# A change to a kernel

A Trainium2 kernel in raw Bass. Each change is traced through the code before it is run; then its result is given, and at the end why.

## The inputs

From the reference program:

~~~python
kernel_name = 'mk_gnn_preln_d2_gnn_r8_07b3c5'
~~~

The reference program's inputs, by name, type and shape:

~~~text
x: float32 [12500, 64]
src: int32 [400000]
dst: int32 [400000]
edge_attr_32: float32 [400000, 32]
edge_weight: float32 [400000]
L1_gnn_Wf: float32 [160, 64]
L1_gnn_bf: float32 [64]
L1_gnn_Ws: float32 [160, 64]
L1_gnn_bs: float32 [64]
L1_gnn_Wm: float32 [64, 64]
L1_gnn_bm: float32 [64]
~~~

## The kernel

This version passes the check below. Parts that the changes do not touch are left out, as marked.

~~~python
from contextlib import ExitStack
import concourse.bass as bass
from concourse import mybir
P = 128
F32 = mybir.dt.float32
BF16 = mybir.dt.bfloat16
I32 = mybir.dt.int32
ALU = mybir.AluOpType
ACT = mybir.ActivationFunctionType
AX = mybir.AxisListType
DVE_ENGINE = mybir.EngineType.DVE
SP_ENGINE = mybir.EngineType.SP
POOL_ENGINE = mybir.EngineType.Pool
ACT_ENGINE = mybir.EngineType.Activation
HOPS = 3
GROUP = 5
GROUPS_IN_BODY = 5
SLOTS = 3
CONV_BODY = 10
BATCH = 7
BY_ACT = 3
EARLY = 2
EPS = 1e-5
def build(nc, x, src_t, dst_t, dst_rows, w_t, attr_t, w_f, w_s, b_f, b_s, w_m, b_m, out):
    NODES, FEAT = x.shape
    TILES = src_t.shape[1]
    EDIM = attr_t.shape[0]
    BODY = GROUP * GROUPS_IN_BODY
    ROUNDS = TILES // BODY
    GROUPS = TILES // GROUP
    NT = -(-NODES // P)
    NT_FULL = NODES // P
    NREST = NODES - NT_FULL * P
    NBATCH = NT // BATCH
    RT = -(-(NODES + P) // (P * BATCH)) * BATCH
    RBATCH = RT // BATCH
    RANKS = RT * P
    F2 = 2 * FEAT
    HALVES = [(0, NT // 2), (NT // 2, NT)]
    chunks = [(a, min(a + 512, TILES)) for a in range(0, TILES, 512)]
    assert dst_t.shape[0] == P and TILES % BODY == 0 and NT % BATCH == 0 and FEAT == 64
    CREDIT = BODY
    CONV_ROUNDS = (GROUPS - 1) // CONV_BODY
    TAIL = range(1, GROUPS - CONV_ROUNDS * CONV_BODY)
    assert CONV_BODY % GROUPS_IN_BODY == 0 and CONV_BODY % 2 == 0
    ctx = ExitStack()
    with ctx:
        def sb(name, shape, dt=F32):
            return ctx.enter_context(nc.sbuf_tensor(name, shape, dt))
        def sem(name):
            return ctx.enter_context(nc.semaphore(name))
        def dram(name, shape, dt=F32):
            return nc.dram_tensor(name, shape, dt, kind="Internal").ap()
        h_table = dram("h_table", (NT * P, FEAT))
        src_table = dram("src_table", (NT * P, F2))
        dst_by_rank = dram("dst_by_rank", (RANKS, 3 * F2), BF16)
        base_dram = dram("base_dram", (TILES, 1))
        rel_rows = dram("rel_rows", (1, TILES * P), BF16)
# ... lines 59 to 66 left out
        first_dst = sb("first_dst", [P, TILES])
        gathered = sb("gathered", [P, BODY, F2])
        idx = sb("idx", [P, BODY], I32)
        msg = sb("msg", [P, SLOTS, GROUP, FEAT + 1])
        pick = sb("pick", [P, GROUPS_IN_BODY, GROUP, P])
        iota = sb("iota", [P, P])
# ... lines 73 to 82 left out
        node_idx = sb("node_idx", [P, 2, BATCH], I32)
        w_src = sb("w_src", [FEAT, F2])
        w_dst = sb("w_dst", [FEAT + 1, F2])
        w_edge = sb("w_edge", [P, F2])
        w_out = sb("w_out", [FEAT + 1, FEAT])
        BP = BATCH * P
        scratch = sb("scratch", [P, 4 * BP])
        flat = gathered[:, :, :].rearrange("p j c -> p (j c)")
        def batch_of(memory, n):
            return memory[:, n * BP:(n + 1) * BP].rearrange("p (m c) -> p m c", m=BATCH)
# ... lines 93 to 102 left out
        Q_WIN = 2 * GROUP * 3 * F2 // 2
        rest = w[:, Q_WIN:Q_WIN + BP].rearrange("p (m c) -> p m c", m=BATCH)
        G1 = GROUP * P
        in_group = scratch[:, 0:4 * G1].rearrange("p (n j c) -> p n j c", n=4, j=GROUP)
        e, lg = in_group[:, 2], in_group[:, 3]
        pick_t = scratch[:, 4 * G1:5 * G1].bitcast(BF16).rearrange("p (s j c) -> p s j c", s=2, j=GROUP)
        rows = first_dst[:, 2 * BATCH * FEAT + 3 * BP // 2:2 * BATCH * FEAT + 3 * BP // 2 + G1].bitcast(BF16).rearrange(
            "p (s e) -> p s e", s=2)
        TROWS = -(-TILES // P)
# ... lines 112 to 117 left out
        psum = ctx.enter_context(nc.psum_tensor("psum", [P, 8 * 512], F32))
# ... lines 119 to 121 left out
        iota_conv = psum[:, 1536:1536 + P]
        ps_z = [psum[:, a:a + G1].rearrange("p (j c) -> p j c", j=GROUP) for a in (2048, 3072)]
        ps_rows = psum[:, 0:TROWS * P].rearrange("p (c e) -> p c e", c=TROWS)
        ps_a = [psum[:, a:a + BP].rearrange("p (m c) -> p m c", m=BATCH) for a in (0, 1024)]
# ... lines 126 to 130 left out
        ROW = 96
# ... lines 132 to 167 left out
        first_stored = sem("first_stored")
        first_loaded = sem("first_loaded")
        regs_ready = sem("regs_ready")
        idx_ready = sem("idx_ready")
        gather_done = [sem(f"gather_done_{j}") for j in range(BODY)]
        slot_free = sem("slot_free")
        pick_ready = sem("pick_ready")
        sums_ready = sem("sums_ready")
        sums_added = sem("sums_added")
        staged_by_pool = sem("staged_by_pool")
        staged_by_act = sem("staged_by_act")
        acc_zero = sem("acc_zero")
        turn_done = sem("turn_done")
        turn_copied = sem("turn_copied")
        spread_ready = sem("spread_ready")
        batch_done = sem("batch_done")
        batch_kept = sem("batch_kept")
        residual_done = sem("residual_done")
        node_stored = sem("node_stored")
        node_loaded = sem("node_loaded")
        nodes_ready = sem("nodes_ready")
        node_idx_ready = sem("node_idx_ready")
        node_rows = [[sem(f"node_rows_{s}_{m}") for m in range(BATCH)] for s in range(2)]
        squares_ready = sem("squares_ready")
        centred = sem("centred")
        x_added = sem("x_added")
        q_turned = sem("q_turned")
        q_copied = sem("q_copied")
        q_done = sem("q_done")
        q_kept = sem("q_kept")
        q_stored = sem("q_stored")
        f_staged = sem("f_staged")
        f_turned = sem("f_turned")
        f_copied = sem("f_copied")
        f_done = sem("f_done")
        p_staged = sem("p_staged")
        p_turned = sem("p_turned")
        p_copied = sem("p_copied")
        p_done = sem("p_done")
        p_kept = sem("p_kept")
        p_stored = sem("p_stored")
        split_steps = sem("split_steps")
        group_loaded = [sem(f"group_loaded_{s}") for s in range(2)]
        rows_turned = sem("rows_turned")
        rows_staged = sem("rows_staged")
        rows_stored = sem("rows_stored")
        rows_loaded = [sem(f"rows_loaded_{s}") for s in range(2)]
        pick_t_ready = sem("pick_t_ready")
        z_done = sem("z_done")
        z_ready = sem("z_ready")
        z_read = sem("z_read")
        gate_arg = sem("gate_arg")
        soft_ready = sem("soft_ready")
        logs_ready = sem("logs_ready")
        act_steps = sem("act_steps")
        gate_ready = sem("gate_ready")
        msg_ready = sem("msg_ready")
        f_kept = sem("f_kept")
        out_stored = [sem(f"out_stored_{s}") for s in range(2)]
        h_table_v = h_table.rearrange("(k p) f -> p k f", p=P)
        src_table_v = src_table.rearrange("(k p) f -> p k f", p=P)
        rank_v = dst_by_rank.rearrange("(p j) (n f) -> p j n f", p=P, n=3)
        block = ctx.enter_context(nc.Block())
        def batches(eng, stages, base=0):
            peeled = len(stages) // 2 * 2
            def step(k, o, looped):
                for d, stage_of in enumerate(stages):
                    if looped or 0 <= k - d < NBATCH:
                        stage_of(base + k - d, k - d, (o - d) % 2)
            for k in range(peeled):
                step(k, k, False)
            with eng.Fori(0, (NBATCH - peeled) // 2) as b:
                for s in range(2):
                    step(b * 2 + (peeled + s), s, True)
            for k in range(NBATCH, NBATCH + len(stages) - 1):
                step(k, k, False)
        def window_ranks(eng, k, some):
            _, ranks = nc.values_load_multi_w_load_instructions(
                first_rank_regs[:, bass.ds(k * 8 + some[0], len(some))], engines=[eng],
                min_val=0, max_val=RANKS - P,
                skip_runtime_bounds_check_because="ranks are at most the number of nodes")
            return zip(some, ranks)
        @block.sync
        def _(sp):
            sp.wait_ge(tail_zeroed, 1)
            for n, (a, z1) in enumerate(HALVES):
                z1 = min(z1, NT_FULL)
                sp.dma_start(xs[:, a:z1, :], x[a * P:z1 * P].rearrange("(k p) f -> p k f", p=P)).then_inc(x_half[n], 16)
            sp.dma_start(xs[0:NREST, NT_FULL, :], x[NT_FULL * P:NODES]).then_inc(x_half[1], 16)
            sp.dma_start(src[:, 0:TILES], src_t).then_inc(src_loaded, 16)
            sp.dma_start(src[:, TILES:TILES + BODY], src_t[:, 0:BODY]).then_inc(src_loaded, 16)
            sp.dma_start(w[:, :], w_t).then_inc(w_loaded, 16)
            for dst_ap, a in ((w_dst[0:FEAT], (0, FEAT)), (w_src[:], (FEAT, F2)), (w_edge[0:EDIM], (F2, F2 + EDIM))):
                sp.dma_start(dst_ap[:, 0:FEAT], w_f[a[0]:a[1]]).then_inc(weights_loaded, 16)
                sp.dma_start(dst_ap[:, FEAT:F2], w_s[a[0]:a[1]]).then_inc(weights_loaded, 16)
            sp.dma_start(w_dst[FEAT:FEAT + 1, 0:FEAT], b_f).then_inc(weights_loaded, 16)
            sp.dma_start(w_dst[FEAT:FEAT + 1, FEAT:F2], b_s).then_inc(weights_loaded, 16)
            sp.dma_start(w_out[0:FEAT, :], w_m).then_inc(weights_loaded, 16)
            sp.dma_start(w_out[FEAT:FEAT + 1, :], b_m).then_inc(weights_loaded, 16)
            for n, (a, z1) in enumerate(HALVES):
                sp.wait_ge(h_ready, n + 1)
# ... lines 269 to 271 left out
            FULL = TILES // P
# ... lines 273 to 296 left out
            def store_parts(b):
                sp.wait_ge(q_kept, b + (CREDIT + 1))
                sp.dma_start(rank_v[:, bass.ds(b * BATCH, BATCH), :, :], parts_out).then_inc(q_stored, 16)
# ... lines 300 to 306 left out
            def load_rows(g, s):
                sp.dma_start(rows[:, s, :], rel_rows[:, bass.ds(g * G1, G1)].to_broadcast([P, G1])).then_inc(rows_loaded[s], 16)
            load_rows(0, 0)
            load_rows(1, 1)
            def load_group(g, s):
                _, ranks = nc.values_load_multi_w_load_instructions(
                    base_regs[:, bass.ds(g * 8, GROUP)], engines=[SP_ENGINE], min_val=0, max_val=RANKS - P,
                    skip_runtime_bounds_check_because="ranks are below the number of nodes")
                sp.wait_ge(z_done, g + (CREDIT - 1))
                sp.dma_start(attr[0:EDIM, s, :], attr_t[:, bass.ds(g * (GROUP * P), GROUP * P)]).then_inc(group_loaded[s], 16)
                for j in range(GROUP):
                    sp.dma_start(q_win[:, s, j, :], dst_by_rank[bass.ds(ranks[j], P), :]).then_inc(group_loaded[s], 16)
                if not isinstance(g, int) or g + 2 < GROUPS:
                    sp.wait_ge(pick_t_ready, g + 1)
                    load_rows(g + 2, s)
# ... lines 322 to 326 left out
            def store_result(b, s):
                sp.wait_ge(f_kept, b + (CREDIT + 1))
                sp.dma_start(out[bass.ds(b * BP, BP), :].rearrange("(k p) f -> p k f", p=P),
                             rows_out[s][:, :, 0:FEAT]).then_inc(out_stored[s], 16)
# ... lines 331 to 342 left out
        def _(pool):
# ... lines 344 to 346 left out
            def gather(out_ap, table, index, done):
                pool.indirect_dma_start(out=out_ap, out_offset=None, in_=table,
                                        in_offset=bass.IndirectOffsetOnAxis(ap=index, axis=0)).then_inc(done, 16)
            def gather_group(phase, i, q, table, width):
                g = (phase * ROUNDS + i) * GROUPS_IN_BODY + q
                pool.wait_ge(idx_ready, g + 1)
                pool.wait_ge(slot_free, g * GROUP + GROUP)
                pool.sem_inc(pool_passed, 1)
                for j in range(GROUP):
                    k = q * GROUP + j
                    gather(gathered[:, k, 0:width], table, idx[:, k:k + 1], gather_done[k])
            def stage_batch(n, k, s):
                windows = window_ranks(POOL_ENGINE, k, range(BY_ACT, BATCH))
                pool.wait_ge(turn_done, n + (CREDIT - 1))
                for m, rank in windows:
                    ins = nc.gpsimd.tensor_copy(stage[s][0:FEAT + 1, m, :], acc[0:FEAT + 1, bass.ds(rank, P)])
                ins.then_inc(staged_by_pool, 1)
            def gather_hop(hop, first_round):
                with pool.Fori(first_round, ROUNDS) as i:
                    for q in range(GROUPS_IN_BODY):
                        gather_group(hop, i, q, h_table, FEAT)
                pool.wait_ge(sums_added, (hop + 1) * TILES + CREDIT)
                pool.wait_ge(first_loaded, 16)
                pool.sem_inc(pool_passed, 1)
                batches(pool, [stage_batch], hop * NBATCH)
            pool.wait_ge(table_ready, 16 * NBATCH)
# ... lines 373 to 380 left out
            with pool.Fori(1, HOPS) as hop:
                pool.wait_ge(table_ready, (hop + 1) * (16 * NBATCH))
                pool.sem_inc(pool_passed, 1)
                gather_hop(hop, 0)
            pool.wait_ge(batch_kept, CREDIT + HOPS * NBATCH)
            a, z1 = HALVES[1]
            nc.gpsimd.tensor_tensor(xs[:, a:z1, :], xs[:, a:z1, :], h[:, a:z1, :], ALU.add).then_inc(x_added, 1)
            nc.gpsimd.memset(acc[0:FEAT, :], 0.0).then_inc(acc_zero, 1)
            pool.wait_ge(table_ready, 16 * NBATCH * (HOPS + 2))
            pool.wait_ge(nodes_ready, 1)
            def gather_ranks(b, s):
                pool.wait_ge(q_turned, b + (CREDIT - 1))
                nc.gpsimd.tensor_copy(node_idx[:, s, :], node_i[:, bass.ds(b * BATCH, BATCH)]).then_inc(node_idx_ready, 1)
                pool.wait_ge(node_idx_ready, b + 1)
                pool.sem_inc(pool_passed, 1)
                for m in range(BATCH):
                    gather(node_rows_at[:, s, m, :], h_table, node_idx[:, s, m:m + 1], node_rows[s][m])
# ... lines 398 to 403 left out
            with pool.Fori(0, ROUNDS) as i:
                for q in range(GROUPS_IN_BODY):
                    gather_group(HOPS, i, q, src_table, F2)
            pool.wait_ge(sums_added, (HOPS + 1) * TILES + CREDIT)
            batches(pool, [stage_batch], HOPS * NBATCH)
            def stage_rows(n, k, s):
                pool.wait_ge(f_turned, n + (CREDIT - 1))
                nc.gpsimd.tensor_copy(stage[s][:, :, 0:FEAT], h[:, bass.ds(n * BATCH, BATCH), :]).then_inc(f_staged, 1)
# ... lines 412 to 414 left out
        def _(act):
            act.sem_inc(slot_free, CREDIT)
            act.sem_inc(p_stored, 16 * CREDIT)
            act.sem_inc(q_stored, 16 * CREDIT)
            act.sem_inc(out_stored[0], 16 * CREDIT)
            act.sem_inc(out_stored[1], 16 * CREDIT)
            act.dma_start(dst_now, dst_t).then_inc(dst_loaded, 16)
            act.dma_start(dst_before[1:P - 15, :], dst_t[0:P - 16, :]).then_inc(dst_loaded, 16)
# ... lines 423 to 425 left out
            def std(n):
                a, z1 = HALVES[(n - 1) % 2]
                act.wait_ge(centred, n)
                nc.scalar.activation(squares[n % 2][:, 0:z1 - a, :], h[:, a:z1, :], ACT.Square).then_inc(squares_ready, 1)
                act.wait_ge(var_ready, n)
                nc.scalar.activation(stats[:, 2, a:z1], stats[:, 1, a:z1], ACT.Sqrt, bias=eps[:, :],
                                     scale=1.0 / FEAT).then_inc(std_ready, 1)
# ... lines 433 to 442 left out
            FULL = TILES // P
            nc.scalar.copy(rows_stage[:, 0:FULL, :], ps_rows[:, 0:FULL, :]).then_inc(rows_staged, 1)
            nc.scalar.copy(rows_stage[0:TILES - FULL * P, FULL, :], ps_rows[0:TILES - FULL * P, FULL, :]).then_inc(rows_staged, 1)
            def scale_group(phase, i, q):
                r = phase * ROUNDS + i
                g = r * GROUPS_IN_BODY + q
                t = i * BODY + q * GROUP
                act.wait_ge(sums_ready, g * GROUP + (CREDIT - GROUP))
                nc.scalar.copy(msg[:, q % SLOTS, :, FEAT], first_dst[:, bass.ds(t, GROUP)])
                for j in range(GROUP):
                    k = q * GROUP + j
                    act.wait_ge(gather_done[k], r * 16 + 16)
                    nc.scalar.activation(msg[:, q % SLOTS, j, 0:FEAT], gathered[:, k, 0:FEAT], ACT.Copy,
                                         scale=w[:, bass.ds(t + j, 1)]).then_inc(slot_free, 1)
                nc.scalar.copy(idx[:, q * GROUP:(q + 1) * GROUP], src[:, bass.ds(t + BODY, GROUP)]).then_inc(idx_ready, 1)
            def stage_batch(n, k, s):
                windows = window_ranks(ACT_ENGINE, k, range(BY_ACT))
                act.wait_ge(turn_done, n + (CREDIT - 1))
                for m, rank in windows:
                    ins = nc.scalar.copy(stage[s][0:FEAT + 1, m, :], acc[0:FEAT + 1, bass.ds(rank, P)])
                ins.then_inc(staged_by_act, 1)
            def copy_turned(n, k, s):
                act.wait_ge(turn_done, n + (CREDIT + 1))
                nc.scalar.copy(turned[s][:, :, 0:FEAT + 1], ps_a[s][:, :, 0:FEAT + 1]).then_inc(turn_copied, 1)
            def keep_batch(n, k, s):
                act.wait_ge(batch_done, n + (CREDIT + 1))
                nc.scalar.copy(h[:, bass.ds(k * BATCH, BATCH), :], ps_b[s][:, :, 0:FEAT]).then_inc(batch_kept, 1)
            act.wait_ge(w_loaded, 16)
            act.wait_ge(flags_ready, 2)
            with act.Fori(0, HOPS) as hop:
                with act.Fori(0, ROUNDS) as i:
                    for q in range(GROUPS_IN_BODY):
                        scale_group(hop, i, q)
                act.wait_ge(sums_added, (hop + 1) * TILES + CREDIT)
                act.wait_ge(first_loaded, 16)
                act.wait_ge(rows_stored, 32)
                act.sem_inc(act_passed, 1)
                batches(act, [stage_batch, copy_turned, keep_batch], hop * NBATCH)
            std(3)
            std(4)
            act.wait_ge(h_ready, 4)
            act.wait_ge(residual_done, 1)
            def copy_node_rows(b):
                act.wait_ge(q_turned, b + (CREDIT + 1))
                nc.scalar.copy(turned[1][0:FEAT, :, :], ps_a[1][0:FEAT, :, :]).then_inc(q_copied, 1)
            with act.Fori(0, NBATCH) as b:
                act.wait_ge(p_turned, b + CREDIT)
                nc.scalar.copy(p_stage[:, :, 0:FEAT], h[:, bass.ds(b * BATCH, BATCH), :]).then_inc(p_staged, 1)
                act.wait_ge(p_turned, b + (CREDIT + 1))
                nc.scalar.copy(turned[0][0:FEAT, :, :], ps_a[0][0:FEAT, :, :]).then_inc(p_copied, 1)
                copy_node_rows(b)
            for b in range(NBATCH, RBATCH):
                copy_node_rows(b)
            def next_indices(g, q):
                nc.scalar.copy(idx[:, q * GROUP:(q + 1) * GROUP],
                               src[:, bass.ds(g * GROUP + BODY, GROUP)]).then_inc(idx_ready, 1)
            def gate_of(g):
                act.wait_ge(gate_arg, g + 1)
                nc.scalar.activation(lg[:, :, 0:FEAT], lg[:, :, 0:FEAT], ACT.Exp).then_inc(gate_ready, 1)
            def log_terms(g, s):
                act.wait_ge(z_ready, g + 1)
                nc.scalar.activation(e, ps_z[s], ACT.Abs).then_inc(act_steps, 1)
                act.wait_ge(act_steps, g * 2 + 1)
                nc.scalar.activation(e, e, ACT.Exp, scale=-1.0).then_inc(act_steps, 1)
                act.wait_ge(act_steps, g * 2 + 2)
                act.wait_ge(msg_ready, g + CREDIT)
                nc.scalar.activation(lg, e, ACT.Ln, bias=1.0).then_inc(logs_ready, 1)
            def conv_step(i, o):
                g = i * CONV_BODY + o
                gate_of(g)
                if not isinstance(i, int) or g + 1 < GROUPS:
                    log_terms(g + 1, (o + 1) % 2)
                    if not isinstance(i, int) or g + 1 + GROUPS_IN_BODY < GROUPS:
                        next_indices(g + 1, (o + 1) % GROUPS_IN_BODY)
            nc.scalar.preload_act_table_set("natural_log_exp_and_others")
            log_terms(0, 0)
            next_indices(0, 0)
            conv_step(0, 0)
            with act.Fori(0, CONV_ROUNDS) as i:
                for o in range(1, CONV_BODY + 1):
                    conv_step(i, o)
            for o in TAIL:
                conv_step(CONV_ROUNDS, o)
            act.wait_ge(sums_added, (HOPS + 1) * TILES + CREDIT)
            batches(act, [stage_batch, copy_turned], HOPS * NBATCH)
            act.wait_ge(residual_done, 2)
            def copy_rows(n, k, s):
                act.wait_ge(f_turned, n + (CREDIT + 1))
                nc.scalar.copy(turned[s][0:FEAT, :, :], ps_a[s][0:FEAT, :, :]).then_inc(f_copied, 1)
            batches(act, [copy_rows])
        @block.tensor
        def _(pe):
            pe.sem_inc(sums_ready, CREDIT)
            pe.sem_inc(p_turned, CREDIT)
            pe.sem_inc(z_done, CREDIT)
            pe.sem_inc(q_turned, CREDIT)
            pe.sem_inc(turn_done, CREDIT)
            pe.sem_inc(batch_done, CREDIT)
            pe.sem_inc(f_turned, CREDIT)
            pe.wait_ge(tri_ready, 1)
            pe.wait_ge(flags_ready, 1)
            for n, (a, z1) in enumerate(chunks):
                pe.matmul(psum[:, n * 512:n * 512 + z1 - a], tri[:, :], is_first[:, a:z1],
                          start=True, stop=True).then_inc(rel_turned, 1)
            for n, (a, z1) in enumerate(chunks):
                pe.wait_ge(rel_copied, n + 1)
                if a == 0:
                    pe.matmul(psum[0:1, 0:1], ident[:, 0:1], is_first[:, 0:1], start=True, stop=True)
                    pe.matmul(psum[0:1, 1:z1], ident[:, 0:1], is_first[:, 1:z1], start=True, stop=False)
                    pe.matmul(psum[0:1, 1:z1], tri[:, P - 1:P], is_first[:, 0:z1 - 1],
                              start=False, stop=True).then_inc(rel_turned, 1)
                else:
                    to = psum[0:1, n * 512:n * 512 + z1 - a]
                    pe.matmul(to, ident[:, 0:1], is_first[:, a:z1], start=True, stop=False)
                    pe.matmul(to, tri[:, P - 1:P], is_first[:, a - 1:z1 - 1],
                              start=False, stop=True).then_inc(rel_turned, 1)
            pe.wait_ge(steps_ready, len(chunks))
            for c in range(TROWS):
                n = min(P, TILES - c * P)
                mm = pe.transpose(ps_rows[0:n, c, :], rel[:, c * P:c * P + n], ident[:, :])
            mm.then_inc(rows_turned, 1)
            pe.wait_ge(rows_staged, 2)
            def sum_group(phase, i, q):
                n0 = ((phase * ROUNDS + i) * GROUPS_IN_BODY + q) * GROUP
                pe.wait_ge(sums_added, n0 + (CREDIT - GROUP))
                for j in range(GROUP):
                    pe.wait_ge(slot_free, n0 + (CREDIT + j + 1))
                    pe.wait_ge(pick_ready, n0 + (j + 1))
                    pe.matmul(ps_sums[q % SLOTS][0:FEAT + 1, j, :], msg[:, q % SLOTS, j, :], pick[:, q, j, :],
                              start=True, stop=True).then_inc(sums_ready, 1)
            def turn_batch(n, k, s):
                pe.wait_ge(staged_by_pool, n + 1)
                pe.wait_ge(staged_by_act, n + 1)
                for m in range(BATCH):
                    mm = pe.transpose(ps_a[s][:, m, 0:FEAT + 1], stage[s][0:FEAT + 1, m, :], ident[0:FEAT + 1, 0:FEAT + 1])
                mm.then_inc(turn_done, 1)
            def spread_batch(n, k, s):
                pe.wait_ge(spread_ready, n + 1)
                pe.wait_ge(batch_kept, n + (CREDIT - 1))
                for m in range(BATCH):
                    mm = pe.matmul(ps_b[s][:, m, 0:FEAT], spread[s][:, m, :], turned[s][:, m, 0:FEAT], start=True, stop=True)
                mm.then_inc(batch_done, 1)
            with pe.Fori(0, HOPS) as hop:
                with pe.Fori(0, ROUNDS) as i:
                    for q in range(GROUPS_IN_BODY):
                        sum_group(hop, i, q)
                batches(pe, [turn_batch, spread_batch], hop * NBATCH)
            def turn_nodes(b):
                pe.wait_ge(p_staged, b + 1)
                pe.sem_inc(pe_passed, 1)
                for m in range(BATCH):
                    mm = pe.transpose(ps_a[0][0:FEAT, m, :], p_stage[:, m, 0:FEAT], ident[:, :])
                mm.then_inc(p_turned, 1)
            def turn_ranks(i, s):
                for m in range(BATCH):
                    pe.wait_ge(node_rows[s][m], i * 16 + 16)
                pe.sem_inc(pe_passed, 1)
                for m in range(BATCH):
                    mm = pe.transpose(ps_a[1][0:FEAT, m, :], node_rows_at[:, s, m, :], ident[:, :])
                mm.then_inc(q_turned, 1)
            def project_nodes(b):
                pe.wait_ge(p_copied, b + 1)
                pe.wait_ge(p_kept, b + CREDIT)
                for m in range(BATCH):
                    mm = pe.matmul(ps_b[0][:, m, :], turned[0][0:FEAT, m, :], w_src[:, :], start=True, stop=True)
                mm.then_inc(p_done, 1)
            def project_ranks(b):
                pe.wait_ge(q_copied, b + 1)
                pe.wait_ge(q_kept, b + CREDIT)
                for m in range(BATCH):
                    mm = pe.matmul(ps_b[1][:, m, :], turned[1][0:FEAT + 1, m, :], w_dst[:, :], start=True, stop=True)
                mm.then_inc(q_done, 1)
            pe.wait_ge(weights_loaded, 16 * 10)
            pe.wait_ge(residual_done, 1)
            with pe.Fori(0, NBATCH // 2) as i:
                for s in range(2):
                    turn_nodes(i * 2 + s)
                    turn_ranks(i, s)
                    project_nodes(i * 2 + s)
                    project_ranks(i * 2 + s)
            for b in range(NBATCH, RBATCH):
                turn_ranks(b // 2, b % 2)
                project_ranks(b)
            pe.wait_ge(p_kept, CREDIT + NBATCH)
            pe.wait_ge(q_kept, CREDIT + RBATCH)
            PHASE0 = HOPS * TILES
            def edge_products(i, o):
                g, s = i * CONV_BODY + o, o % 2
                pe.wait_ge(pick_t_ready, g + 1)
                pe.wait_ge(group_loaded[s], (i * (CONV_BODY // 2) + (o // 2 + 1)) * (16 * (GROUP + 1)))
                pe.wait_ge(z_read, g + (CREDIT - 1))
                for j in range(GROUP):
                    for n in range(3):
                        pe.matmul(ps_z[s][:, j, :], pick_t[:, s, j, :], q_win[:, s, j, n * F2:(n + 1) * F2],
                                  start=(n == 0), stop=False)
                    mm = pe.matmul(ps_z[s][:, j, :], attr[:, s, j * P:(j + 1) * P], w_edge[:, :], start=False, stop=True)
                mm.then_inc(z_done, 1)
            def sum_messages(i, o):
                g, s = i * CONV_BODY + o, o % 2
                pe.wait_ge(msg_ready, g + (CREDIT + 1))
                pe.wait_ge(pick_ready, g * GROUP + (PHASE0 + GROUP))
                pe.wait_ge(sums_added, g * GROUP + (PHASE0 + CREDIT - GROUP))
                for j in range(GROUP):
                    if j == GROUP - 1:
                        pe.wait_ge(sums_added, g * GROUP + (PHASE0 + CREDIT))
                    pe.matmul(conv_sums[s][j][0:FEAT], msg[:, s, j, 0:FEAT], pick[:, o % GROUPS_IN_BODY, j, :],
                              start=True, stop=True).then_inc(sums_ready, 1)
            def conv_step(i, o):
                looped = not isinstance(i, int)
                if looped or i * CONV_BODY + o + 2 < GROUPS:
                    edge_products(i, o + 2)
                sum_messages(i, o)
            for g in range(2):
                edge_products(0, g)
            conv_step(0, 0)
            with pe.Fori(0, CONV_ROUNDS) as i:
                for o in range(1, CONV_BODY + 1):
                    conv_step(i, o)
            for o in TAIL:
                conv_step(CONV_ROUNDS, o)
            batches(pe, [turn_batch, spread_batch], HOPS * NBATCH)
            def turn_rows(n, k, s):
                pe.wait_ge(f_staged, n + 1)
                pe.sem_inc(pe_passed, 1)
                for m in range(BATCH):
                    mm = pe.transpose(ps_a[s][0:FEAT, m, :], stage[s][:, m, 0:FEAT], ident[:, :])
                mm.then_inc(f_turned, 1)
            def last_products(n, k, s):
                pe.wait_ge(f_copied, n + 1)
                pe.wait_ge(f_kept, n + (CREDIT - 1))
                for m in range(BATCH):
                    mm = pe.matmul(ps_b[s][:, m, 0:FEAT], turned[s][0:FEAT + 1, m, :], w_out[:, :], start=True, stop=True)
                mm.then_inc(f_done, 1)
            batches(pe, [turn_rows, last_products])
        @block.vector
        def _(dve):
            v = nc.vector
            count = [0]
            def step(ins):
                count[0] += 1
                ins.then_inc(dve_chain, 1)
                dve.wait_ge(dve_chain, count[0])
            step(v.memset(w_edge[:, :], 0.0))
            v.memset(xs[:, NT_FULL, :], 0.0).then_inc(tail_zeroed, 1)
            dve.sem_inc(sums_added, CREDIT)
            dve.sem_inc(p_kept, CREDIT)
            dve.sem_inc(q_kept, CREDIT)
            dve.sem_inc(batch_kept, CREDIT)
            dve.sem_inc(z_read, CREDIT)
            dve.sem_inc(msg_ready, CREDIT)
            dve.sem_inc(f_kept, CREDIT)
            step(v.memset(dst_before[0:1, 0:1], -1))
            step(v.memset(eps[:, :], EPS))
            step(v.memset(attr[:, :, :], 0.0))
            dve.wait_ge(consts_made, 3)
            step(v.tensor_copy(iota[:, :], iota_i[:, :]))
            step(v.tensor_copy(part[:, 0:1], part_i[:, :]))
            step(v.tensor_copy(nbase[:, :], nbase_i[:, :]))
            step(v.tensor_scalar(part[:, 1:2], part[:, 0:1], 1.0, None, ALU.is_ge))
            step(v.tensor_scalar(part[:, 2:3], part[:, 0:1], float(P), None, ALU.mult))
            step(v.tensor_scalar(part[:, 3:4], part[:, 0:1], -1.0, None, ALU.mult))
            step(v.tensor_scalar(ident[:, :], iota[:, :], part[:, 0:1], None, ALU.is_equal))
            v.tensor_scalar(tri[:, :], iota[:, :], part[:, 0:1], part[:, 1:2], ALU.is_ge, ALU.mult).then_inc(tri_ready, 1)
            def layer_norm(n):
                for half, (a, z1) in enumerate(HALVES):
                    mean, hh = stats[:, 0, a:z1], h[:, a:z1, :]
                    if n == 0:
                        dve.wait_ge(x_half[half], 16 * (half + 1))
                    elif half == 1:
                        dve.wait_ge(x_added, 1)
                    step(v.tensor_reduce(mean, xs[:, a:z1, :], AX.X, ALU.add))
                    step(v.tensor_scalar(mean, mean, 1.0 / FEAT, None, ALU.mult))
                    v.tensor_tensor(hh, xs[:, a:z1, :], mean.unsqueeze(2).to_broadcast([P, z1 - a, FEAT]),
                                    ALU.subtract).then_inc(centred, 1)
                for half, (a, z1) in enumerate(HALVES):
                    hh = h[:, a:z1, :]
                    dve.wait_ge(squares_ready, 2 * n + half + 1)
                    v.tensor_reduce(stats[:, 1, a:z1], squares[(half + 1) % 2][:, 0:z1 - a, :], AX.X, ALU.add).then_inc(var_ready, 1)
                    dve.wait_ge(std_ready, 2 * n + half + 1)
                    step(v.reciprocal(stats[:, 3, a:z1], stats[:, 2, a:z1]))
                    v.scalar_tensor_tensor(out=hh, in0=hh, scalar=0.0,
                                           in1=stats[:, 3, a:z1].unsqueeze(2).to_broadcast([P, z1 - a, FEAT]),
                                           op0=ALU.max, op1=ALU.mult).then_inc(h_ready, 1)
            dve.wait_ge(dst_loaded, 64)
            v.tensor_tensor(is_first, dst_now, dst_before, ALU.not_equal).then_inc(flags_ready, 1)
            dve.wait_ge(flags_ready, 1)
            v.tensor_tensor(first_dst[:, :], is_first, dst_now, ALU.mult).then_inc(flags_ready, 1)
            dve.wait_ge(flags_ready, 2)
            layer_norm(0)
            dve.wait_ge(src_loaded, 32)
            v.tensor_copy(idx[:, :], src[:, 0:BODY]).then_inc(idx_ready, GROUPS_IN_BODY)
            dve.wait_ge(last_loaded, 16)
            dve.wait_ge(rel_turned, 2 * len(chunks))
            step(v.tensor_scalar(is_last_below, last_dst, part[0:NT, 2:3], None, ALU.is_lt))
            step(v.tensor_reduce(small[0:NT, 1:2], is_last_below, AX.X, ALU.add))
            step(v.tensor_scalar(small[0:NT, 1:2], small[0:NT, 1:2], float(TILES - 1), None, ALU.min))
            v.tensor_copy(small_i[0:NT, 0:1], small[0:NT, 1:2]).then_inc(at_ready, 1)
            step(v.memset(ones_row, 1.0))
            dve.wait_ge(steps_ready, len(chunks))
            v.tensor_tensor_scan(base_row, ones_row, steps_row, -1.0, ALU.mult, ALU.add).then_inc(base_ready, 1)
            dve.wait_ge(base_ready, 1)
            v.tensor_copy(base_regs.rearrange("o (g e) -> o g e", e=8)[:, :, 0:GROUP],
                          base_row.rearrange("o (g e) -> o g e", e=GROUP)).then_inc(regs_ready, 1)
            def first_ranks():
                dve.wait_ge(at_gathered, 32)
                step(v.tensor_scalar(below, dst_at, part[0:NT, 2:3], None, ALU.is_lt))
                step(v.tensor_tensor(differs[:, 1:P], dst_at[:, 1:P], dst_at[:, 0:P - 1], ALU.not_equal))
                step(v.memset(differs[:, 0:1], 1.0))
                step(v.tensor_tensor(below, below, differs, ALU.mult))
                step(v.tensor_reduce(small[0:NT, 2:3], below, AX.X, ALU.add))
                step(v.tensor_tensor(small[0:NT, 3:4], small[0:NT, 2:3], small[0:NT, 0:1], ALU.add))
                v.tensor_copy(small_i[0:NT, 1:2], small[0:NT, 3:4]).then_inc(first_ready, 1)
            def make_picks(g, s, numbers):
                v.tensor_tensor(pick[:, s, :, :], numbers.unsqueeze(1).to_broadcast([P, GROUP, P]),
                                rel[:, bass.ds(g * GROUP, GROUP)].unsqueeze(2).to_broadcast([P, GROUP, P]),
                                ALU.is_equal).then_inc(pick_ready, GROUP)
            def load_bases(g):
                _, ranks = nc.values_load_multi_w_load_instructions(
                    base_regs[:, bass.ds(g * 8, GROUP)], engines=[DVE_ENGINE],
                    min_val=0, max_val=RANKS - P,
                    skip_runtime_bounds_check_because="ranks are below the number of nodes")
                return ranks
            def add_sums(n0, ranks, height, ps_sum):
                dve.wait_ge(sums_ready, n0 + (CREDIT + GROUP))
                for j in range(GROUP):
                    dve.wait_ge(sums_added, n0 + (CREDIT + j))
                    to = acc[0:height, bass.ds(ranks[j], P)]
                    v.tensor_tensor(to, to, ps_sum[j][0:height], ALU.add).then_inc(sums_added, 1)
            def make_spread(n, k, s):
                dve.wait_ge(turn_copied, n + 1)
                dve.wait_ge(batch_done, n + (CREDIT - 1))
                for m in range(BATCH):
                    ins = v.tensor_scalar(spread[s][:, m, :], iota[:, :], nbase[:, bass.ds(k * BATCH + m, 1)],
                                          turned[s][:, m, FEAT:FEAT + 1], ALU.add, ALU.is_equal)
                ins.then_inc(spread_ready, 1)
            def hop_step(hop, i, q):
                g = i * GROUPS_IN_BODY + q
                ranks = load_bases(g)
                if not isinstance(i, int) or g + 2 < GROUPS:
                    make_picks(g + 2, (q + 2) % GROUPS_IN_BODY, iota_ps)
                add_sums(hop * TILES + g * GROUP, ranks, FEAT + 1, [ps_sums[q % SLOTS][:, j, :] for j in range(GROUP)])
            dve.wait_ge(rel_copied, len(chunks))
            step(v.tensor_copy(iota_ps, iota[:, :]))
            def begin_hop(hop):
                v.memset(acc[0:FEAT + 1, :], 0.0).then_inc(acc_zero, 1)
                dve.wait_ge(acc_zero, hop + 1)
                dve.wait_ge(batch_kept, hop * NBATCH + CREDIT)
                dve.sem_inc(dve_passed, 1)
                for g in range(2):
                    make_picks(g, g, iota_ps)
            def rest_of_hop(hop, first_round):
                with dve.Fori(first_round, ROUNDS - 1) as i:
                    for q in range(GROUPS_IN_BODY):
                        hop_step(hop, i, q)
                for q in range(GROUPS_IN_BODY):
                    hop_step(hop, ROUNDS - 1, q)
                batches(dve, [make_spread], hop * NBATCH)
                dve.wait_ge(turn_done, (hop + 1) * NBATCH + CREDIT)
# ... lines 801 to 804 left out
            first_ranks()
            rest_of_hop(0, EARLY)
            with dve.Fori(1, HOPS) as hop:
                begin_hop(hop)
                rest_of_hop(hop, 0)
            dve.wait_ge(batch_kept, CREDIT + HOPS * NBATCH)
            a, z1 = HALVES[0]
            step(v.tensor_tensor(xs[:, a:z1, :], xs[:, a:z1, :], h[:, a:z1, :], ALU.add))
            dve.wait_ge(table_ready, 16 * NBATCH * (HOPS + 1))
            layer_norm(1)
            dve.wait_ge(h_ready, 4)
            step(v.memset(turned[0][FEAT:FEAT + 1, :, :], 1.0))
            v.memset(turned[1][FEAT:FEAT + 1, :, :], 1.0).then_inc(residual_done, 1)
            dve.wait_ge(node_loaded, 16)
            v.tensor_copy(node_i[:, :], node_f[:, :]).then_inc(nodes_ready, 1)
            def keep_products(b):
                dve.wait_ge(p_done, b + 1)
                dve.wait_ge(p_stored, b * 16 + 16 * CREDIT)
                v.tensor_copy(rows_out[0], ps_b[0]).then_inc(p_kept, 1)
            def keep_parts(b):
                dve.wait_ge(q_done, b + 1)
                dve.wait_ge(q_stored, b * 16 + 16 * CREDIT)
                k = b * 3
                v.tensor_copy(parts_out[:, :, 0, :], ps_b[1]).then_inc(split_steps, 1)
                dve.wait_ge(split_steps, k + 1)
                v.tensor_tensor(rest, ps_b[1], parts_out[:, :, 0, :], ALU.subtract).then_inc(split_steps, 1)
                dve.wait_ge(split_steps, k + 2)
                v.tensor_copy(parts_out[:, :, 1, :], rest).then_inc(split_steps, 1)
                dve.wait_ge(split_steps, k + 3)
                v.tensor_tensor(parts_out[:, :, 2, :], rest, parts_out[:, :, 1, :], ALU.subtract).then_inc(q_kept, 1)
            with dve.Fori(0, NBATCH // 2) as i:
                for s in range(2):
                    keep_products(i * 2 + s)
                    keep_parts(i * 2 + s)
            for b in range(NBATCH, RBATCH):
                keep_parts(b)
            dve.wait_ge(p_stored, 16 * (CREDIT + NBATCH))
            dve.wait_ge(q_stored, 16 * (CREDIT + RBATCH))
            dve.wait_ge(acc_zero, HOPS + 1)
            def edge_sum(i, o):
                g, q = i * CONV_BODY + o, o % GROUPS_IN_BODY
                dve.wait_ge(z_done, g + (CREDIT + 1))
                for j in range(GROUP):
                    dve.wait_ge(gather_done[q * GROUP + j],
                                i * (16 * CONV_BODY // GROUPS_IN_BODY) + 16 * (o // GROUPS_IN_BODY + HOPS * ROUNDS + 1))
                v.tensor_tensor(ps_z[o % 2], ps_z[o % 2], gathered[:, q * GROUP:(q + 1) * GROUP, :], ALU.add).then_inc(z_ready, 1)
                dve.wait_ge(z_ready, g + 1)
                dve.sem_inc(slot_free, GROUP)
            def log_sums(g, z):
                dve.wait_ge(logs_ready, g + 1)
                v.scalar_tensor_tensor(out=lg[:, :, 0:FEAT], in0=z[:, :, 0:FEAT], scalar=0.0, in1=lg[:, :, 0:FEAT],
                                       op0=ALU.min, op1=ALU.subtract).then_inc(gate_arg, 1)
                v.scalar_tensor_tensor(out=lg[:, :, FEAT:F2], in0=z[:, :, FEAT:F2], scalar=0.0, in1=lg[:, :, FEAT:F2],
                                       op0=ALU.max, op1=ALU.add).then_inc(soft_ready, 1)
            def messages(g, s):
                dve.wait_ge(gate_ready, g + 1)
                dve.wait_ge(soft_ready, g + 1)
                dve.sem_inc(z_read, 1)
                v.tensor_tensor(msg[:, s, :, 0:FEAT], lg[:, :, 0:FEAT], lg[:, :, FEAT:F2], ALU.mult).then_inc(msg_ready, 1)
            def turn_pick(g, s, loads):
                dve.wait_ge(rows_loaded[s], loads * 16)
                dve.wait_ge(z_done, g + (CREDIT - 1))
                v.tensor_scalar(pick_t[:, s, :, :].rearrange("p j c -> p (j c)"), rows[:, s, :], part[:, 0:1], None,
                                ALU.is_equal).then_inc(pick_t_ready, 1)
            def conv_step(i, o):
                looped = not isinstance(i, int)
                g = i * CONV_BODY + o
                if looped or g:
                    ranks = load_bases(g - 1)
                log_sums(g, ps_z[o % 2])
                if looped or g + 1 < GROUPS:
                    edge_sum(i, o + 1)
                messages(g, o % 2)
                if looped or g + 3 < GROUPS:
                    make_picks(g + 3, (o + 3) % GROUPS_IN_BODY, iota_conv)
                    turn_pick(g + 3, (o + 3) % 2, i * (CONV_BODY // 2) + ((o + 3) // 2 + 1))
                if looped or g:
                    add_sums(g * GROUP + (HOPS * TILES - GROUP), ranks, FEAT, conv_sums[(o - 1) % 2])
            step(v.tensor_copy(iota_conv, iota[:, :]))
            for g in range(3):
                make_picks(g, g, iota_conv)
            turn_pick(0, 0, 1)
            turn_pick(1, 1, 1)
            edge_sum(0, 0)
            turn_pick(2, 0, 2)
            conv_step(0, 0)
            with dve.Fori(0, CONV_ROUNDS) as i:
                for o in range(1, CONV_BODY + 1):
                    conv_step(i, o)
            for o in TAIL:
                conv_step(CONV_ROUNDS, o)
            add_sums((GROUPS - 1) * GROUP + HOPS * TILES, load_bases(GROUPS - 1), FEAT, conv_sums[(GROUPS - 1) % 2])
            dve.wait_ge(sums_added, (HOPS + 1) * TILES + CREDIT)
            def add_batch(n, k, s):
                dve.wait_ge(batch_done, n + (CREDIT + 1))
                to = h[:, bass.ds(k * BATCH, BATCH), :]
                v.tensor_tensor(to, to, ps_b[s][:, :, 0:FEAT], ALU.add).then_inc(batch_kept, 1)
            batches(dve, [make_spread, add_batch], HOPS * NBATCH)
            dve.wait_ge(batch_kept, CREDIT + (HOPS + 1) * NBATCH)
            step(v.memset(turned[0][FEAT:FEAT + 1, :, :], 1.0))
            v.memset(turned[1][FEAT:FEAT + 1, :, :], 1.0).then_inc(residual_done, 1)
            def result(n, k, s):
                dve.wait_ge(f_done, n + 1)
                dve.wait_ge(out_stored[s], (n - s) * 8 + 16 * CREDIT)
                v.scalar_tensor_tensor(out=rows_out[s][:, :, 0:FEAT], in0=ps_b[s][:, :, 0:FEAT], scalar=0.0,
                                       in1=xs[:, bass.ds(n * BATCH, BATCH), :],
                                       op0=ALU.max, op1=ALU.add).then_inc(f_kept, 1)
            batches(dve, [result])
def kernel(x, src, dst, edge_attr_32, edge_weight, L1_gnn_Wf, L1_gnn_bf, L1_gnn_Ws, L1_gnn_bs, L1_gnn_Wm, L1_gnn_bm):
    import numpy as np
    import concourse.bacc as bacc
    from concourse.bass_utils import run_bass_kernel_spmd
    def cols(a):
        return np.ascontiguousarray(np.asarray(a).reshape(-1, P).T)
    arrays = {
        "x": np.ascontiguousarray(x),
        "src_t": cols(src),
        "dst_t": cols(dst),
        "dst_rows": np.ascontiguousarray(np.asarray(dst).reshape(-1, P)),
        "w_t": cols(edge_weight),
        "attr_t": np.ascontiguousarray(np.asarray(edge_attr_32).T),
        "w_f": np.ascontiguousarray(L1_gnn_Wf),
        "w_s": np.ascontiguousarray(L1_gnn_Ws),
# ... lines 928 to 933 left out
    args = [nc.dram_tensor(name, a.shape, mybir.dt.from_np(a.dtype), kind="ExternalInput").ap()
            for name, a in arrays.items()]
    out = nc.dram_tensor("out", arrays["x"].shape, F32, kind="ExternalOutput").ap()
# ... lines 937 to 940 left out
~~~

## The check

Each version is built for the chip and then run in the instruction-level simulator with its race detector on. The run must end, and the outputs must be finite and agree with the reference within bounds. A version can fail by a data race, a semaphore race, a deadlock, NaN or inf, wrong values, a read of memory that it has not written, or a refusal by the build. The simulator fills memory that was never written with NaN and refuses most reads of bytes that still belong to an earlier tile. The race detector takes semaphore waits and drains, with what follows from them, as order. Queue order serves between TensorE's matmuls and transposes, except in the row-tile case below; on another engine it does not order a compute instruction's write after an earlier compute instruction's read, whatever the distance. It also counts as data races, when nothing orders them, two engines on one PSUM bank and 32-partition quadrant, reads included; two matmuls from different row tiles of one tiling mode into one bank and quadrant; and two Pool instructions in which different Q7 cores both read or both write the same 16 partitions, the cores being counted from each operand's start partition. A wait on an engine's compute instruction covers its earlier compute instructions. Most reads of SBUF or PSUM bytes last written under another tensor's name are refused, padding included.

## Change 1, to the kernel above

~~~diff
--- before.py
+++ after.py
@@ -215,7 +215,6 @@
         pick_t_ready = sem("pick_t_ready")
         z_done = sem("z_done")
         z_ready = sem("z_ready")
-        z_read = sem("z_read")
         gate_arg = sem("gate_arg")
         soft_ready = sem("soft_ready")
         logs_ready = sem("logs_ready")
@@ -496,9 +495,10 @@
             def next_indices(g, q):
                 nc.scalar.copy(idx[:, q * GROUP:(q + 1) * GROUP],
                                src[:, bass.ds(g * GROUP + BODY, GROUP)]).then_inc(idx_ready, 1)
-            def gate_of(g):
+            def gate_of(g, z):
+                act.wait_ge(soft_ready, g + 1)
                 act.wait_ge(gate_arg, g + 1)
-                nc.scalar.activation(lg[:, :, 0:FEAT], lg[:, :, 0:FEAT], ACT.Exp).then_inc(gate_ready, 1)
+                nc.scalar.activation(z[:, :, 0:FEAT], lg[:, :, 0:FEAT], ACT.Exp).then_inc(gate_ready, 1)
             def log_terms(g, s):
                 act.wait_ge(z_ready, g + 1)
                 nc.scalar.activation(e, ps_z[s], ACT.Abs).then_inc(act_steps, 1)
@@ -509,7 +509,7 @@
                 nc.scalar.activation(lg, e, ACT.Ln, bias=1.0).then_inc(logs_ready, 1)
             def conv_step(i, o):
                 g = i * CONV_BODY + o
-                gate_of(g)
+                gate_of(g, ps_z[o % 2])
                 if not isinstance(i, int) or g + 1 < GROUPS:
                     log_terms(g + 1, (o + 1) % 2)
                     if not isinstance(i, int) or g + 1 + GROUPS_IN_BODY < GROUPS:
@@ -630,7 +630,7 @@
                 g, s = i * CONV_BODY + o, o % 2
                 pe.wait_ge(pick_t_ready, g + 1)
                 pe.wait_ge(group_loaded[s], (i * (CONV_BODY // 2) + (o // 2 + 1)) * (16 * (GROUP + 1)))
-                pe.wait_ge(z_read, g + (CREDIT - 1))
+                pe.wait_ge(msg_ready, g + (CREDIT - 1))
                 for j in range(GROUP):
                     for n in range(3):
                         pe.matmul(ps_z[s][:, j, :], pick_t[:, s, j, :], q_win[:, s, j, n * F2:(n + 1) * F2],
@@ -688,7 +688,6 @@
             dve.sem_inc(p_kept, CREDIT)
             dve.sem_inc(q_kept, CREDIT)
             dve.sem_inc(batch_kept, CREDIT)
-            dve.sem_inc(z_read, CREDIT)
             dve.sem_inc(msg_ready, CREDIT)
             dve.sem_inc(f_kept, CREDIT)
             step(v.memset(dst_before[0:1, 0:1], -1))
@@ -852,15 +851,14 @@
                 dve.sem_inc(slot_free, GROUP)
             def log_sums(g, z):
                 dve.wait_ge(logs_ready, g + 1)
+                v.scalar_tensor_tensor(out=lg[:, :, FEAT:F2], in0=z[:, :, FEAT:F2], scalar=0.0, in1=lg[:, :, FEAT:F2],
+                                       op0=ALU.max, op1=ALU.add).then_inc(soft_ready, 1)
                 v.scalar_tensor_tensor(out=lg[:, :, 0:FEAT], in0=z[:, :, 0:FEAT], scalar=0.0, in1=lg[:, :, 0:FEAT],
                                        op0=ALU.min, op1=ALU.subtract).then_inc(gate_arg, 1)
-                v.scalar_tensor_tensor(out=lg[:, :, FEAT:F2], in0=z[:, :, FEAT:F2], scalar=0.0, in1=lg[:, :, FEAT:F2],
-                                       op0=ALU.max, op1=ALU.add).then_inc(soft_ready, 1)
-            def messages(g, s):
+            def messages(g, s, z):
                 dve.wait_ge(gate_ready, g + 1)
                 dve.wait_ge(soft_ready, g + 1)
-                dve.sem_inc(z_read, 1)
-                v.tensor_tensor(msg[:, s, :, 0:FEAT], lg[:, :, 0:FEAT], lg[:, :, FEAT:F2], ALU.mult).then_inc(msg_ready, 1)
+                v.tensor_tensor(msg[:, s, :, 0:FEAT], z[:, :, 0:FEAT], lg[:, :, FEAT:F2], ALU.mult).then_inc(msg_ready, 1)
             def turn_pick(g, s, loads):
                 dve.wait_ge(rows_loaded[s], loads * 16)
                 dve.wait_ge(z_done, g + (CREDIT - 1))
@@ -874,7 +872,7 @@
                 log_sums(g, ps_z[o % 2])
                 if looped or g + 1 < GROUPS:
                     edge_sum(i, o + 1)
-                messages(g, o % 2)
+                messages(g, o % 2, ps_z[o % 2])
                 if looped or g + 3 < GROUPS:
                     make_picks(g + 3, (o + 3) % GROUPS_IN_BODY, iota_conv)
                     turn_pick(g + 3, (o + 3) % 2, i * (CONV_BODY // 2) + ((o + 3) // 2 + 1))
~~~

### Trace

1. The hunks, in order.
 - Semaphore declarations: `z_read` goes away.
 - ACT `gate_of(g, z)`: adds a wait on `soft_ready` at g + 1. The Exp now writes `z[:, :, 0:FEAT]` in PSUM instead of `lg[:, :, 0:FEAT]` in SBUF.
 - ACT `conv_step`: passes `ps_z[o % 2]`.
 - PE `edge_products`: waits on `msg_ready` at g + CREDIT - 1, where `z_read` was.
 - DVE prologue: drops the credit on `z_read`.
 - DVE `log_sums`: the max/add instruction (`soft_ready`) now precedes the min/subtract one (`gate_arg`).
 - DVE `messages(g, s, z)`: drops `dve.sem_inc(z_read, 1)` and takes `in0` from `z[:, :, 0:FEAT]`.
 - DVE `conv_step`: passes `ps_z[o % 2]`.

2. Names and callers. In the printed lines `z_read` occurs in four places: the declaration, the PE wait, the credit and the increment. All four are removed. `gate_of` and `messages` are each called once, inside their `conv_step`, and both calls carry the new argument. The peeled step 0, the Fori body and `TAIL` all go through `conv_step`.

3. Geometry. G1 = 5 * 128 = 640 floats. `ps_z[0]` is floats 2048..2687, which is bank 4 for j = 0..3 and bank 5 for j = 4. `ps_z[1]` is 3072..3711, banks 6 and 7. `iota_conv` at 1536 is bank 3. The slice `z[:, :, 0:FEAT]` has shape [128, 5, 64], the same as `lg[:, :, 0:FEAT]` and `msg[:, s, :, 0:FEAT]`. Because CONV_BODY = 10 is even, o % 2 equals g % 2 in every round and in the tail, so ACT and DVE choose the same half as PE.

4. Operand legality. ACT may write 4-byte dtypes to PSUM, and `psum` is F32. `messages` has one PSUM input (`z`) and one SBUF input (`lg`), within the limit of one PSUM tensor input that the Trainium skill's "PSUM — Partial Sum Buffer" states for VectorE. The reordered `log_sums` instructions keep their operands: one PSUM, one SBUF. All start at partition 0.

5. Does Exp(g) collide with DVE accesses in its banks? Take g = 0, banks 4 and 5. DVE reads them in the max/add instruction (columns 64..127 of each j) and then in the min/subtract one. Both columns share banks, so Exp must follow both. ACT waits `soft_ready` ≥ 1 and `gate_arg` ≥ 1, each attached to the instruction in question. DVE's next work is `edge_sum(0, 1)` on `ps_z[1]`, banks 6 and 7. Then `messages` waits `gate_ready` ≥ 1 before it touches banks 4 and 5. No overlap remains between the two engines.

6. Does Exp(g) race with earlier writes or ACT's own reads of `ps_z`? The chain is PE `z_done`, DVE `edge_sum` to `z_ready`, then ACT Abs after `act.wait_ge(z_ready, g + 1)`. Abs increments `act_steps`, and `act.wait_ge(act_steps, g * 2 + 1)` waits for it before the second step. Exp(g) comes later still, so the read of `ps_z` by Abs is ordered before the overwrite. Nothing after `log_sums(g)` needs the old z in columns 0..63: `messages` reads only the gate there, and `lg[:, :, FEAT:F2]` holds the softplus.

7. While DVE `messages(g)` reads `ps_z[g % 2]`, what may ACT and PE be doing? ACT, after Exp(g), enters `log_terms(g + 1)`, whose Abs reads `ps_z[(g + 1) % 2]`. For g = 0 that is banks 6 and 7 against 4 and 5. Its Ln touches SBUF only. PE may be at `edge_products(g + 2)`, which writes exactly the banks that `messages(g)` reads, so its wait decides.

8. The PE wait with numbers; CREDIT = BODY = 25.
 - `edge_products(0)` waits `msg_ready` ≥ 24 and `edge_products(1)` ≥ 25. Both are met by `dve.sem_inc(msg_ready, CREDIT)`.
 - `edge_products(2)` waits ≥ 26, that is, `messages(0)` complete, since the increment sits on the multiply.
 - A middle trip, g = 12, waits ≥ 36: 25 plus messages 0..10, and group 10 is the last user of `ps_z[0]`.
 - The last, g = GROUPS - 1, waits for messages up to GROUPS - 3.
 The removed increment on `z_read` stood before the multiply and would not have covered the new PSUM read; the new wait does. It also covers Exp(g), which `messages(g)` waited for through `gate_ready`.

9. Could the later release of `ps_z` close a cycle? PE's `conv_step(g)` issues `edge_products(g + 2)`, then `sum_messages(g)`, which already waits `msg_ready` ≥ g + 26. The edge wait is g + 2 + 24 = g + 26, the same value. `messages(g)` on DVE stands behind `edge_sum(g + 1)`, which needs `z_done` of g + 1; that was issued in PE step g - 1, and its `msg_ready` wait needs messages only up to `messages(g - 1)`. `add_sums` for g - 1 comes after `messages(g)` and needs `sum_messages(g - 1)`, which is in PE step g - 1. ACT's Exp(g) needs only `log_sums(g)`, and Ln(g + 1) needs `messages(g)`. No cycle.

10. Is `msg_ready` sound as a second gate? Its increments all come from DVE: the credit first, then the multiplies, one per group. Consecutive multiplies are separated by waits that themselves depend on earlier ones: the `logs_ready` wait for g + 1 depends on `msg_ready` of g. Each threshold is met by one set of increments only.

11. Same-engine hazards on `lg`. Exp(g) reads `lg[:, :, 0:FEAT]`, and Ln(g + 1) on ACT overwrites it. Queue order would not suffice, but `act.wait_ge(msg_ready, g + CREDIT)` inside `log_terms`, called with g + 1, demands `messages(g)`, which followed `gate_ready` of g. On DVE, `messages` reads `lg[:, :, FEAT:F2]` after `soft_ready` ≥ g + 1, kept. The two `log_sums` instructions write disjoint columns, and each reads only its own columns, so swapping them is neutral.

12. `edge_sum(g + 2)` overwrites the gate that `messages(g)` read, both on DVE. The order runs through `msg_ready`, PE's matmuls and `z_done`, closed by `dve.wait_ge(z_done, g + (CREDIT + 1))`. The first matmul of each j has start set, so it overwrites the stale exponentials; ACT writes leave the written-bits alone.

13. Other users of banks 4..7. The definition of `conv_sums` is left out; the wait before j = GROUP - 1 suggests a bank shared by both parities. The loop already writes `ps_z` with DVE beside those sums, so placement there is not decided by a printed line, and the verdict does not rest on it. After the loop, `sum_messages` waits for the last `messages`, and PE's `spread_batch` comes behind it and behind `spread_ready`, so the last gate read is over.

14. Weighing. Values are unchanged: the same Exp argument and the same fp32 product. The riskiest new access is the `messages` read of `ps_z` against PE's refill two groups on. It is closed by `pe.wait_ge(msg_ready, g + (CREDIT - 1))`, with `act.wait_ge(soft_ready, g + 1)` closing the bank overlap between Exp and DVE. No fault was found; the forecast is that the version passes.

Verdict before the run: it passes the check (chance of passing: 91 in 100).

### Result

The version passed the check. It also gave the right result on a Trainium2 chip.

## Why change 1 passed

A near version failed with a data race:

~~~text
PsumBankConflict: PSUM bank conflict (core 0): Activation WRITE(psum) and the earlier DVE READ(psum) both use PSUM bank 4, partitions 0-31, and nothing orders them: the earlier instruction is DVE instruction #11690 and engine Activation is only synchronized with DVE instructions through #11689.
[cut]
~~~

From that version to this one:

~~~diff
--- before.py
+++ after.py
@@ -497,4 +497,5 @@
                                src[:, bass.ds(g * GROUP + BODY, GROUP)]).then_inc(idx_ready, 1)
             def gate_of(g, z):
+                act.wait_ge(soft_ready, g + 1)
                 act.wait_ge(gate_arg, g + 1)
                 nc.scalar.activation(z[:, :, 0:FEAT], lg[:, :, 0:FEAT], ACT.Exp).then_inc(gate_ready, 1)
@@ -851,8 +852,8 @@
             def log_sums(g, z):
                 dve.wait_ge(logs_ready, g + 1)
+                v.scalar_tensor_tensor(out=lg[:, :, FEAT:F2], in0=z[:, :, FEAT:F2], scalar=0.0, in1=lg[:, :, FEAT:F2],
+                                       op0=ALU.max, op1=ALU.add).then_inc(soft_ready, 1)
                 v.scalar_tensor_tensor(out=lg[:, :, 0:FEAT], in0=z[:, :, 0:FEAT], scalar=0.0, in1=lg[:, :, 0:FEAT],
                                        op0=ALU.min, op1=ALU.subtract).then_inc(gate_arg, 1)
-                v.scalar_tensor_tensor(out=lg[:, :, FEAT:F2], in0=z[:, :, FEAT:F2], scalar=0.0, in1=lg[:, :, FEAT:F2],
-                                       op0=ALU.max, op1=ALU.add).then_inc(soft_ready, 1)
             def messages(g, s, z):
                 dve.wait_ge(gate_ready, g + 1)
~~~

The riskiest place is the Exp in `gate_of`, which now writes `z[:, :, 0:FEAT]` in the PSUM banks that DVE's `log_sums` reads. Both `log_sums` instructions read `z`: columns FEAT..F2 and columns 0..FEAT lie in the same banks. The rule, from the check and from the Trainium skill's "PSUM — Partial Sum Buffer", is that two engines must not be in one bank and quadrant unordered, disjoint columns included.

`gate_arg` covers the min/subtract read. The max/add read is covered by `act.wait_ge(soft_ready, g + 1)`, and also because that instruction now stands before the one that increments `gate_arg`.

The near version had neither. There the max/add came second and ACT waited only on `gate_arg`. Its message says Activation was synchronized with DVE through #11689 while the read was #11690, in bank 4, the first bank of `ps_z[0]`: likely the min/subtract and the max/add directly after it.

The other new access is the read of `z` in `messages`. `dve.wait_ge(gate_ready, g + 1)` orders it after Exp, and PE's refill of that half waits `pe.wait_ge(msg_ready, g + (CREDIT - 1))`, which for group 2 is 26, reached only when `messages(0)` has finished.

The trace in hindsight. Step 5 decided it: it took both `log_sums` reads, saw that their columns share banks, and named the two waits; step 8 closed the refill by PE.

Step 2's count holds: the sem line, the two `sem_inc` lines and the PE wait are four lines. Step 9's "Exp(g) needs only `log_sums(g)`" holds too: Exp(g) stands behind Ln(g) on ACT, which needs `messages(g - 1)`, but `log_sums(g)` already waits for Ln(g) through `logs_ready`. No cycle follows.

Step 13 touches the left-out `conv_sums`; the pass in the simulator leaves no reported conflict there.

To carry over. When an engine's result is moved into a PSUM bank that another engine has just read, check that the writer waits for the last of that engine's reads of the bank, other columns included, and that the bank's next refill waits for the new reader.
